# Bidirectional selective state-space scan with a top-1 mixture of experts

A Trainium2 kernel in Tile, and a series of changes to it. Each change is traced through the code, then its result is given.

The kernel treats every (batch, direction) pair as a unit and runs 16 scan states per unit, one per loop step, over two 128-channel halves of length 512. ScalarE forms the decays and copies PSUM out, TensorE projects, transposes and sums the states, VectorE runs the scans, and GpSimd multiplies by C and shares the routing with VectorE. The dictionary `plan` attaches the preparation of the next unit, the conclusion of the previous one and the expert layer to a step and a kind; within a step "ev" and "ev2" are issued before the scans and "dv", "pe" and "pe2" after them. PSUM is shared as four slots in `ps_b` for scan inputs and most of unit 0's preparation, two in `ps_mm` for everything else passing through, and one in `ps_y` for the state sum. Waits follow from tile accesses in code order, and a tile must obtain a slot of its tag before its first write.

## The inputs

The reference program's inputs, by name, type and shape:

~~~text
L0_attn_x: float32 [8, 512, 128]
L0_attn_ln_g: float32 [128]
L0_attn_ln_b: float32 [128]
L0_attn_combine_w: float32 [128, 256]
L0_attn_combine_b: float32 [128]
L0_attn_f_in_w: float32 [512, 128]
L0_attn_f_conv_w: float32 [256, 4]
L0_attn_f_conv_b: float32 [256]
L0_attn_f_x_w: float32 [40, 256]
L0_attn_f_dt_w: float32 [256, 8]
L0_attn_f_dt_b: float32 [256]
L0_attn_f_A_log: float32 [256, 16]
L0_attn_f_D: float32 [256]
L0_attn_f_out_w: float32 [128, 256]
L0_attn_b_in_w: float32 [512, 128]
L0_attn_b_conv_w: float32 [256, 4]
L0_attn_b_conv_b: float32 [256]
L0_attn_b_x_w: float32 [40, 256]
L0_attn_b_dt_w: float32 [256, 8]
L0_attn_b_dt_b: float32 [256]
L0_attn_b_A_log: float32 [256, 16]
L0_attn_b_D: float32 [256]
L0_attn_b_out_w: float32 [128, 256]
L0_ffn_router_w: float32 [8, 128]
L0_ffn_gate_w: float32 [8, 352, 128]
L0_ffn_up_w: float32 [8, 352, 128]
L0_ffn_down_w: float32 [8, 128, 352]
~~~

## The kernel

This version passes the check below.

~~~python
from collections import defaultdict
from contextlib import ExitStack
from types import SimpleNamespace
import concourse.bass as bass
import concourse.tile as tile
from concourse import mybir
from concourse._compat import with_exitstack
from concourse.masks import make_identity
F32 = mybir.dt.float32
BF16 = mybir.dt.bfloat16
I32 = mybir.dt.int32
AF = mybir.ActivationFunctionType
ALU = mybir.AluOpType
AX = mybir.AxisListType
P = 128
EPS = 1e-5
DIRS = ("f", "b")
L, D, DI, R, NS, KC, E = 512, 128, 256, 8, 16, 4, 8
NH, NJ = DI // P, L // P
BY_ACT = tuple(sorted((1, 3, 5, 7, 9, 11, 13, 15, 14)))
FIRST_BY_ACT = (3, 5, 7, 11, 13, 15)
LAST_BY_ACT, LAST_C = (1, 3, 5, 7, 9, 11, 13, 15, 4, 6, 10, 12, 14), (11, 13, 15)
ROWS, ROW_C, ROW_DT = 3 * NS, 64, 96
NX = ROW_DT + R
def columns():
    at, n = {}, 0
    fields = [("ln_g", 1), ("ln_b", 1), ("rout", E)]
    for d in DIRS:
        fields += [
            ((d, k), w) for k, w in (
                ("in", 2 * DI), ("conv_w", NH * KC), ("conv_b", NH), ("A_log", NH * NS),
                ("D", NH), ("x", NH * NX),
            )
        ]
    for d in DIRS:
        fields.append(((d, "out"), DI))
    fields += [("comb", 2 * D), ("dt", 2 * DI), ("comb_b", D)]
    for k, w in fields:
        at[k] = slice(n, n + w)
        n += w
    return at, n
@with_exitstack
def block_kernel(ctx: ExitStack, tc: tile.TileContext, a: dict, out: bass.AP):
    nc = tc.nc
    x = a["x"]
    NB = x.shape[0]
    NT = NB * NJ
    NC = a["expert_w"].shape[2] // (3 * P)
    NK = NT + E - 1
    PS = bass.MemoryType.PSUM
    def pool(name, bufs, **k):
        return ctx.enter_context(tc.tile_pool(name=name, bufs=bufs, **k))
    const, big, tmp = pool("const", 1), pool("big", 1), pool("tmp", 1)
    two, stp, rep, ffn = pool("two", 2), pool("stp", 4), pool("rep", 6), pool("ffn", 4)
    ps_y, ps_b = pool("ps_y", 1, space=PS), pool("ps_b", 4, space=PS)
    ps_mm = pool("ps_mm", 2, space=PS)
    dram = pool("dram", 1, space=bass.MemoryType.DRAM)
    def mm(shape, name):
        return ps_mm.tile(shape, F32, tag="mm", name=name)
    def term(shape, name):
        return ps_b.tile(shape, F32, tag="b", name=name)
    xt = big.tile([P, NT, D], F32, name="xt")
    at, width = columns()
    pk = const.tile([P, width], F32, name="pk")
    cuts = [0, at["f", "conv_w"].start, at["b", "in"].start, at["f", "out"].start, width]
    for b in range(NB):
        nc.sync.dma_start(
            xt[:, b * NJ : (b + 1) * NJ, :], x[b].rearrange("(j p) h -> p j h", p=P)
        )
    for lo, hi in zip(cuts, cuts[1:]):
        nc.scalar.dma_start(pk[:, lo:hi], a["pack"][:, lo:hi])
    def halves(k, n):
        return pk[:, at[k]].rearrange("p (h n) -> p h n", n=n)
    rout = pk[:, at["rout"]]
    comb = halves("comb", D)
    comb_b = pk[0:1, at["comb_b"]]
    w = {}
    for i, d in enumerate(DIRS):
        w[d, "in"] = pk[:, at[d, "in"]]
        w[d, "out"] = pk[:, at[d, "out"]]
        w[d, "dt"] = halves("dt", DI)[ROW_DT : NX + 1, i, :]
        for k, n in (("conv_w", KC), ("conv_b", 1), ("A_log", NS), ("D", 1), ("x", NX)):
            w[d, k] = halves((d, k), n)
    eps = const.tile([P, 1], F32, name="eps")
    nc.gpsimd.memset(eps, EPS)
    ident = const.tile([P, P], F32, name="ident")
    make_identity(nc, ident)
    exch = const.tile([P, P], F32, name="exch")
    nc.gpsimd.memset(exch, 0.0)
    nc.gpsimd.affine_select(
        out=exch, in_=exch, compare_op=ALU.not_equal, fill=1.0,
        base=-(P - 1), pattern=[[1, P]], channel_multiplier=1,
    )
    cdt = const.tile([P, L], F32, name="cdt")
    nc.gpsimd.memset(cdt[ROW_DT:], 1.0)
    before = const.tile([P, P], F32, name="before")
    nc.gpsimd.memset(before, 1.0)
    nc.gpsimd.affine_select(
        out=before, in_=before, compare_op=ALU.is_gt, fill=0.0,
        base=0, pattern=[[1, P]], channel_multiplier=-1,
    )
    ones = const.tile([P, P], F32, name="ones")
    nc.gpsimd.memset(ones, 1.0)
    ramp = const.tile([P, NK + 1], F32, name="ramp")
    nc.gpsimd.iota(
        ramp, pattern=[[1, NK + 1]], base=0, channel_multiplier=0,
        allow_small_or_imprecise_dtypes=True,
    )
    steps = const.tile([P, NT], F32, name="steps")
    nc.gpsimd.tensor_scalar_mul(steps, ramp[:, :NT], float(P))
    begins = const.tile([P, E], F32, name="begins")
    nc.gpsimd.memset(begins, 0.0)
    desc = const.tile([P, E], F32, name="desc")
    nc.gpsimd.iota(
        desc, pattern=[[-1, E]], base=E, channel_multiplier=0,
        allow_small_or_imprecise_dtypes=True,
    )
    sel = const.tile([ROWS, NS, P], BF16, name="sel")
    empty = const.tile([P, D + 1], F32, name="empty")
    nc.gpsimd.memset(empty, 0.0)
    nc.gpsimd.iota(
        empty[:, D:], pattern=[[0, 1]], base=NT * P, channel_multiplier=1,
        allow_small_or_imprecise_dtypes=True,
    )
    def weights(d):
        A = const.tile([P, NH, NS], F32, name=f"{d}_A")
        nc.scalar.activation(A, w[d, "A_log"], AF.Exp)
        nc.scalar.mul(A, A, -1.0)
        w[d, "A"] = A
        dd = const.tile([P, NH, P], F32, name=f"{d}_dd")
        for h in range(NH):
            nc.gpsimd.tensor_scalar_mul(dd[:, h, :], ident, w[d, "D"][:, h, :])
        w[d, "dd"] = dd
    def selector():
        nothing = const.tile([P, 1], F32, name="nothing")
        nc.vector.memset(nothing, 0.0)
        for k in range(3):
            nc.gpsimd.affine_select(
                out=sel,
                in_=sel if k else nothing[:ROWS].unsqueeze(2).to_broadcast([ROWS, NS, P]), compare_op=ALU.not_equal, fill=1.0,
                base=-k * NS, pattern=[[-1, NS], [0, P]], channel_multiplier=1,
            )
    def project_weights(d, di):
        mo = const.tile([P, NH, D], F32, name=f"{d}_mo")
        p = mm([P, NH, D], f"pm_{d}")
        for h in range(NH):
            nc.tensor.matmul(
                p[:, h, :], w[d, "out"][:, h * P : (h + 1) * P], comb[:, di, :],
                start=True, stop=True,
            )
        w[d, "mo"] = mo
        return lambda: nc.scalar.copy(mo, p)
    mv = const.tile([P, NT, 2], F32, name="mv")
    rs = const.tile([P, NT], F32, name="rs")
    rs2 = const.tile([P, NT], F32, name="rs2")
    var = const.tile([P, NT], F32, name="var")
    nw = const.tile([P, NT], F32, name="nw")
    xn = {}
    more = const.tile([P, NT], F32, name="more")
    less = const.tile([P, NT], F32, name="less")
    both = const.tile([P, NT], F32, name="both")
    off = const.tile([P, NT], F32, name="off")
    def stats(t):
        st = two.tile([P, 6], F32, tag="st", name=f"st_{t}", bufs=4)
        nc.vector.bn_stats(st, xt[:, t, :])
        nc.vector.bn_aggr(mv[:, t, :], st)
    def inverse_root(dst, src, bias):
        nc.scalar.activation(dst, src, AF.Ln, bias=bias)
        nc.scalar.activation(dst, dst, AF.Exp, scale=-0.5)
    def newton(eng, dst, src, tmp_):
        eng.tensor_mul(tmp_, dst, dst)
        eng.tensor_mul(tmp_, tmp_, src)
        eng.tensor_scalar(tmp_, tmp_, -0.5, 1.5, ALU.mult, ALU.add)
        eng.tensor_mul(dst, dst, tmp_)
    def roots(lo, hi):
        k = slice(lo, hi)
        eng = nc.gpsimd if lo else nc.vector
        eng.tensor_scalar_add(var[:, k], mv[:, k, 1], EPS)
        yield
        inverse_root(rs[:, k], mv[:, k, 1], eps)
        yield
        newton(eng, rs[:, k], var[:, k], nw[:, k])
        eng.tensor_mul(less[:, k], mv[:, k, 0], rs[:, k])
        eng.tensor_scalar_mul(less[:, k], less[:, k], -1.0)
        eng.tensor_scalar_add(more[:, k], rs[:, k], 1.0)
        eng.tensor_mul(var[:, k], rs[:, k], rs[:, k])
        eng.tensor_mul(var[:, k], var[:, k], mv[:, k, 1])
        eng.tensor_scalar_add(var[:, k], var[:, k], EPS)
        yield
        inverse_root(rs2[:, k], var[:, k], 0.0)
        yield
        newton(eng, rs2[:, k], var[:, k], nw[:, k])
        eng.tensor_mul(both[:, k], rs[:, k], rs2[:, k])
        eng.tensor_mul(off[:, k], less[:, k], rs2[:, k])
    def first_norm(t):
        if t % 8 == 0:
            xn[t // 8] = ffn.tile([P, 8, D + 1], F32, tag="we", name=f"xn_{t}", bufs=5)
            nc.gpsimd.iota(
                xn[t // 8][:, :, D], pattern=[[P, 8]], base=t * P, channel_multiplier=1,
                allow_small_or_imprecise_dtypes=True,
            )
        dst = xn[t // 8][:, t % 8, :D]
        if t >= NJ and t % 2:
            nc.gpsimd.tensor_scalar(
                dst, xt[:, t, :], rs[:, t : t + 1], less[:, t : t + 1], ALU.mult, ALU.add
            )
        else:
            nc.scalar.activation(
                dst, xt[:, t, :], AF.Identity, bias=less[:, t : t + 1], scale=rs[:, t : t + 1]
            )
    GROUP = 4
    M = {}
    def logits(b):
        if b == 0:
            room = ffn.tile([P, GROUP * NC * P], F32, tag="g", name="room", bufs=1)
            for i, k in enumerate(("pl", "hot", "num", "rank")):
                M[k] = room[:, i * NT * E : (i + 1) * NT * E]
            M["past"] = room[:, 4 * NT * E :]
            for k in ("pl", "hot", "rank"):
                M[k] = M[k].rearrange("p (t e) -> p t e", e=E)
        p = M["pt", b] = mm([P, L], f"pt_{b}")
        for j in range(NJ):
            nc.tensor.transpose(
                p[:, j * P : (j + 1) * P], xn[b // 2][:, b % 2 * NJ + j, :D], ident
            )
    def turned(b):
        M["xnT", b] = two.tile([P, L], F32, name=f"xnT_{b}", tag="xnT", bufs=1)
        nc.scalar.copy(M["xnT", b], M["pt", b])
    def logits_mm(b):
        p = M["pl", b] = mm([P, NJ, E], f"pl_{b}")
        for j in range(NJ):
            nc.tensor.matmul(
                p[:, j, :], M["xnT", b][:, j * P : (j + 1) * P], rout, start=True, stop=True
            )
    def logits_end(b):
        nc.scalar.copy(M["pl"][:, b * NJ : (b + 1) * NJ, :], M["pl", b])
    def arrange():
        pl = M["pl"]
        def largest(src):
            mx = mm([P, NT], "mx")
            nc.vector.tensor_reduce(mx, src, AX.X, ALU.max)
            return mx.unsqueeze(2).to_broadcast([P, NT, E])
        hot = M["hot"]
        nc.vector.tensor_tensor(hot, pl, largest(pl), ALU.is_equal)
        yield
        nc.gpsimd.tensor_mul(hot, hot, desc.unsqueeze(1).to_broadcast([P, NT, E]))
        yield
        nc.vector.tensor_tensor(hot, hot, largest(hot), ALU.is_equal)
        yield
        flat = hot.rearrange("p t e -> p (t e)")
        p = mm([P, 2, NT, E], "p_rank")
        for i, m in enumerate((before, ones)):
            nc.tensor.matmul(
                p[:, i].rearrange("p t e -> p (t e)"), m, flat, start=True, stop=True
            )
        yield
        num, rank = M["num"].rearrange("p (e t) -> p e t", e=E), M["rank"]
        nc.scalar.copy(num, p[:, 1].rearrange("p t e -> p e t"))
        nc.scalar.copy(rank, p[:, 0])
        yield
        run = M["pl"].rearrange("p t e -> p (t e)").rearrange("p (e t) -> p e t", e=E)
        for e in range(E):
            nc.vector.tensor_tensor_scan(
                run[:, e, :], ones[:, :NT], p[:, 1, :, e], 0.0, ALU.mult, ALU.add
            )
        yield
        small = mm([P, 3, E], "small")
        count, tiles, ends = (small[:, i] for i in range(3))
        nc.vector.tensor_copy(count, run[:, :, NT - 1])
        over = M["past"][:, : E * NT].rearrange("p (e t) -> p e t", e=E)
        nc.vector.tensor_tensor(
            over, count.unsqueeze(2).to_broadcast([P, E, NT]),
            steps.unsqueeze(1).to_broadcast([P, E, NT]), ALU.is_gt,
        )
        nc.vector.tensor_reduce(tiles, over, AX.X, ALU.add)
        nc.vector.tensor_tensor_scan(ends, ones[:, :E], tiles, 0.0, ALU.mult, ALU.add)
        n = E - 1
        nc.vector.tensor_scalar_mul(begins[:, 1:], ends[:, :n], float(P))
        past = M["past"][:, : (NK + 1) * n].rearrange("p (k e) -> p k e", e=n)
        nc.vector.tensor_tensor(
            past, ramp.unsqueeze(2).to_broadcast([P, NK + 1, n]),
            ends[:, :n].unsqueeze(1).to_broadcast([P, NK + 1, n]), ALU.is_ge,
        )
        whose = const.tile([P, NK + 1], F32, name="whose")
        nc.vector.tensor_reduce(whose, past, AX.X, ALU.add)
        M["whose"] = const.tile([P, NK + 1], I32, name="whose_i")
        yield
        nc.gpsimd.tensor_copy(M["whose"], whose)
        nc.gpsimd.tensor_sub(run, run, num)
        nc.gpsimd.tensor_add(run, run, begins.unsqueeze(2).to_broadcast([P, E, NT]))
        nc.gpsimd.tensor_add(rank, rank, run.rearrange("p e t -> p t e"))
        nc.gpsimd.tensor_mul(rank, rank, hot)
        yield
        mx = const.tile([P, NT], F32, name="mx")
        nc.vector.tensor_reduce(mx, rank, AX.X, ALU.add)
        yield
        M["row"] = const.tile([P, NT], I32, name="row_i")
        nc.gpsimd.tensor_copy(M["row"], mx)
    sorted_in = dram.tile([NK * P, D + 1], F32, name="sorted_in")
    by_token = dram.tile([(NT + 1) * P, D], F32, name="by_token")
    def clear(k):
        n = min(GROUP, NK - k)
        nc.sync.dma_start(
            sorted_in[k * P : (k + n) * P, :].rearrange("(k p) h -> p k h", p=P),
            empty.unsqueeze(1).to_broadcast([P, n, D + 1]),
        )
    def scatter(t):
        i = nc.gpsimd.indirect_dma_start(
            sorted_in[:, :], bass.IndirectOffsetOnAxis(ap=M["row"][:, t : t + 1], axis=0),
            xn[t // 8][:, t % 8, :], None,
        )
        tc.add_to_no_dep_group("scatter", i.ins)
    T, G = {}, {}
    def expert_load(k):
        e = nc.sync.value_load(M["whose"][0:1, k : k + 1], min_val=0, max_val=E - 1)
        T[k] = ffn.tile([P, 3, NC, P], F32, tag="we", name=f"we_{k}", bufs=5)
        nc.sync.dma_start(
            T[k].rearrange("p g c i -> p (g c i)"),
            a["expert_w"][bass.ds(e, 1), :, :].rearrange("o p k -> p (o k)"),
        )
    def rows_of(ks, t):
        return t[ks[0] * P : (ks[-1] + 1) * P, :].rearrange("(k p) h -> p k h", p=P)
    def tokens_load(ks):
        t = G[ks[0], "x"] = ffn.tile(
            [P, GROUP, D + 1], F32, tag="xe", name=f"xe_{ks[0]}", bufs=1
        )
        nc.sync.dma_start(t[:, : len(ks), :], rows_of(ks, sorted_in))
    def expert_in(ks):
        p = G[ks[0], "p"] = mm([P, GROUP, P], f"pxe_{ks[0]}")
        for i in range(len(ks)):
            nc.tensor.transpose(p[:, i, :], G[ks[0], "x"][:, i, :D], ident)
    def expert_in_end(ks):
        t = ffn.tile([P, GROUP, P], F32, tag="xeT", name=f"xeT_{ks[0]}", bufs=1)
        nc.scalar.copy(t[:, : len(ks)], G[ks[0], "p"][:, : len(ks)])
        G[ks[0], "xT"] = t
        G[ks[0], "to"] = two.tile([P, GROUP], I32, tag="to", name=f"to_{ks[0]}")
        nc.gpsimd.tensor_copy(G[ks[0], "to"][:, : len(ks)], G[ks[0], "x"][:, : len(ks), D])
    def pieces(ks, b):
        return range(4 * b, min(4 * b + 4, len(ks) * NC))
    def expert_mm(ks, b, which):
        p = G[ks[0], which, b] = mm([P, 4, P], f"pg_{ks[0]}{which}{b}")
        for q in pieces(ks, b):
            i, c = divmod(q, NC)
            nc.tensor.matmul(
                p[:, q - 4 * b, :], T[ks[i]][:, which, c, :], G[ks[0], "xT"][:, i, :],
                start=True, stop=True,
            )
    def part_of_g(ks, b):
        q = pieces(ks, b)
        g = G[ks[0], "g"].rearrange("p k c i -> p (k c) i")
        return g[:, q[0] : q[-1] + 1], len(q)
    def expert_gate_end(ks, b):
        if b == 0:
            G[ks[0], "g"] = ffn.tile(
                [P, GROUP, NC, P], F32, tag="g", name=f"g_{ks[0]}", bufs=1
            )
        g, n = part_of_g(ks, b)
        nc.scalar.copy(g, G[ks[0], 0, b][:, :n])
    def expert_silu(ks):
        g = G[ks[0], "g"][:, : len(ks)]
        nc.scalar.activation(g, g, AF.Silu)
    def expert_up_end(ks, b):
        g, n = part_of_g(ks, b)
        nc.vector.tensor_mul(g, g, G[ks[0], 1, b][:, :n])
    def expert_down(ks, part):
        if part == 0:
            G[ks[0], "p"] = mm([P, GROUP, D], f"pde_{ks[0]}")
        p = G[ks[0], "p"]
        for i, k in list(enumerate(ks))[2 * part : 2 * part + 2]:
            for c in range(NC):
                nc.tensor.matmul(
                    p[:, i, :], G[ks[0], "g"][:, i, c, :], T[k][:, 2, c, :],
                    start=(c == 0), stop=(c == NC - 1),
                )
    def expert_down_end(ks):
        ye = ffn.tile([P, GROUP, D], F32, tag="ye", name=f"ye_{ks[0]}", bufs=1)
        nc.scalar.copy(ye[:, : len(ks)], G[ks[0], "p"][:, : len(ks)])
        G[ks[0], "y"] = ye
    def send(ks, i):
        d = nc.gpsimd.indirect_dma_start(
            by_token[:, :],
            bass.IndirectOffsetOnAxis(ap=G[ks[0], "to"][:, i : i + 1], axis=0),
            G[ks[0], "y"][:, i, :], None,
        )
        tc.add_to_no_dep_group("send", d.ins)
    def fetch(b):
        t = G["out", b] = ffn.tile(
            [P, NJ, D], F32, tag=("xe", "xeT", "ye")[b % 3], name=f"moe_{b}", bufs=1
        )
        nc.sync.dma_start(
            t, by_token[b * L : (b + 1) * L, :].rearrange("(j p) h -> p j h", p=P)
        )
    def fetch_end(b):
        xs = xt[:, b * NJ : (b + 1) * NJ, :]
        nc.gpsimd.tensor_add(xs, xs, G["out", b])
    units = [(b, d) for b in range(NB) for d in DIRS]
    S = {}
    C = [{} for _ in units]
    def prepare(v):
        b, d = units[v]
        eng = nc.gpsimd if v else nc.vector
        here = v in (1, 3, 4, 5)
        ends_log = v in (4, 5)
        bank = mm if v else term
        c = C[v]
        cw, cb = w[d, "conv_w"], w[d, "conv_b"]
        def norm():
            S[b] = tmp.tile([P, NJ, D], F32, tag="xm", name=f"xm_{b}")
            for j in range(NJ):
                t = b * NJ + j
                nc.scalar.activation(
                    S[b][:, j, :], xt[:, t, :], AF.Identity,
                    bias=off[:, t : t + 1], scale=both[:, t : t + 1],
                )
        def residual():
            for t in range(b * NJ, (b + 1) * NJ):
                nc.gpsimd.tensor_scalar(
                    xt[:, t, :], xt[:, t, :], more[:, t : t + 1], less[:, t : t + 1],
                    ALU.mult, ALU.add,
                )
        def turn():
            p = c["p"] = bank([P, L], f"ptm_{v}")
            for j in range(NJ):
                dst = p[:, j * P : (j + 1) * P]
                if d == "f":
                    nc.tensor.transpose(dst, S[b][:, j, :], ident)
                else:
                    nc.tensor.matmul(dst, S[b][:, NJ - 1 - j, :], exch, start=True, stop=True)
        def turn_end():
            c["xin"] = tmp.tile([P, L], F32, name=f"xin_{v}", tag="xin")
            nc.scalar.activation(
                c["xin"], c["p"], AF.Identity, bias=pk[:, at["ln_b"]], scale=pk[:, at["ln_g"]]
            )
        def inner(h):
            p = c["pi", h] = bank([P, L], f"pi_{v}{h}")
            nc.tensor.matmul(
                p, w[d, "in"][:, h * P : (h + 1) * P], c["xin"], start=True, stop=True
            )
        def inner_end(h):
            if h == 0:
                c["acc"] = tmp.tile([P, NH, L], F32, tag="q", name=f"acc_{v}")
            nc.scalar.activation(
                c["acc"][:, h, :], c["pi", h], AF.Identity,
                bias=cb[:, h, :], scale=cw[:, h, KC - 1 : KC],
            )
        def conv(hs=range(NH)):
            for k in range(1, KC):
                for h in hs:
                    nc.vector.scalar_tensor_tensor(
                        c["acc"][:, h, k:], c["pi", h][:, : L - k],
                        cw[:, h, KC - 1 - k : KC - k], c["acc"][:, h, k:], ALU.mult, ALU.add,
                    )
        def gates(k):
            p = c["pz", k] = bank([P, 2, DI], f"pz_{v}{k}")
            for j in range(2):
                t = (k * 2 + j) * P
                nc.tensor.matmul(
                    p[:, j, :], c["xin"][:, t : t + P], w[d, "in"][:, DI:],
                    start=True, stop=True,
                )
        def silu():
            c["z"] = two.tile([P, NJ, DI], F32, tag="z", name=f"z_{v}")
            c["u"] = two.tile([P, NH, L], F32, tag="u", name=f"u_{v}")
            for h in range(NH):
                nc.scalar.activation(c["u"][:, h, :], c["acc"][:, h, :], AF.Silu)
            for k in range(2):
                nc.scalar.activation(c["z"][:, 2 * k : 2 * k + 2, :], c["pz", k], AF.Silu)
        def after_silu():
            nc.scalar.preload_act_table_set("natural_log_exp_and_others")
        def proj():
            p = c["px"] = bank([P, L], f"px_{v}")
            for h in range(NH):
                nc.tensor.matmul(
                    p[:NX], w[d, "x"][:, h, :], c["u"][:, h, :],
                    start=(h == 0), stop=(h == NH - 1),
                )
        def tokens_b():
            p = c["pbt"] = bank([P, NJ, NS], f"pbt_{v}")
            for j in range(NJ):
                nc.tensor.transpose(
                    p[:, j, :], cdt[:NS, j * P : (j + 1) * P], ident[:NS, :NS]
                )
        def proj_end():
            nc.scalar.copy(cdt[:NX], c["px"][:NX])
            c["cd"] = dram.tile([NS, L], F32, tag="cd", name=f"cd_{v}", bufs=3)
            nc.sync.dma_start(c["cd"], cdt[ROW_C : ROW_C + NS])
            c["bc"] = two.tile([ROWS, L], BF16, tag="bc", name=f"bc_{v}")
            c["rest"] = tmp.tile([2 * NS, L], F32, tag="rest", name=f"rest_{v}")
            nc.scalar.copy(c["bc"], c["px"][:ROWS])
        def tokens_b_end():
            c["bt"] = two.tile([P, NJ, NS], F32, tag="bt", name=f"bt_{v}")
            nc.scalar.copy(c["bt"], c["pbt"])
        def split(k):
            m = (2 - k) * NS
            src = c["rest"] if k else cdt
            eng.tensor_sub(c["rest"][:m], src[:m], c["bc"][:m])
        def split_end(k):
            m = (2 - k) * NS
            nc.scalar.copy(c["bc"][:m], c["rest"][:m])
        def steps_of(h):
            p = c["pd", h] = bank([P, L], f"pd_{v}{h}")
            nc.tensor.matmul(
                p, w[d, "dt"][:, h * P : (h + 1) * P], cdt[ROW_DT : NX + 1],
                start=True, stop=True,
            )
        def size(h):
            if h == 0:
                c["q"] = tmp.tile([P, NH, L], F32, tag="q", name=f"q_{v}")
            nc.scalar.activation(c["q"][:, h, :], c["pd", h], AF.Abs)
        def powers(k=slice(0, NH)):
            if k.start == 0:
                c["ln"] = tmp.tile([P, NH, L], F32, tag="yt", name=f"ln_{v}")
            q = c["q"][:, k]
            nc.scalar.activation(q, q, AF.Exp, scale=-1.0)
            nc.scalar.activation(c["ln"][:, k], q, AF.Ln, bias=1.0)
        def lost(k=slice(0, NH)):
            if k.start == 0:
                c["w"] = tmp.tile([P, NH, L], F32, tag="w", name=f"w_{v}")
            if v == 0:
                nc.vector.tensor_scalar(
                    c["w"][:, k], c["q"][:, k], 1.0, 1.0, ALU.add, ALU.subtract
                )
            else:
                nc.vector.scalar_tensor_tensor(
                    c["w"], c["q"], 1.0,
                    c["one"].unsqueeze(2).to_broadcast([P, NH, L]), ALU.add, ALU.subtract,
                )
        def one():
            c["one"] = mm([P, 1], f"one_{v}")
            nc.tensor.matmul(c["one"], ones[0:1, :], ones[0:1, 0:1], start=True, stop=True)
        def log1p(k=slice(0, NH)):
            x, y = c["w"][:, k], c["ln"][:, k]
            eng.tensor_sub(x, c["q"][:, k], x)
            if not ends_log:
                eng.tensor_add(x, x, y)
        def delta(h):
            if h == 0:
                c["delta"] = two.tile([P, NH, L], F32, tag="delta", name=f"delta_{v}")
                c["du"] = two.tile([P, NH, L], F32, tag="du", name=f"du_{v}")
            p, dst = c["pd", h], c["delta"][:, h, :]
            nc.vector.scalar_tensor_tensor(
                p if here else dst, p, 0.0, c["w"][:, h, :], ALU.max, ALU.add
            )
            if ends_log:
                nc.vector.tensor_add(p, p, c["ln"][:, h, :])
            if here:
                nc.vector.tensor_mul(c["du"][:, h, :], p, c["u"][:, h, :])
                nc.scalar.copy(dst, p)
        def times_u(h):
            if not here:
                eng.tensor_mul(c["du"][:, h, :], c["delta"][:, h, :], c["u"][:, h, :])
        def tokens_du(h):
            p = c["pdu", h] = mm([P, NJ, P], f"pdu_{v}{h}")
            for j in range(NJ):
                nc.tensor.transpose(
                    p[:, j, :], c["du"][:, h, j * P : (j + 1) * P], ident
                )
        def tokens_du_end(h):
            if h == 0:
                c["dut"] = two.tile([P, NJ, DI], F32, tag="dut", name=f"dut_{v}")
            nc.scalar.copy(c["dut"][:, :, h * P : (h + 1) * P], c["pdu", h])
        do = lambda f, *k: lambda: f(*k)
        if v == 0:
            return SimpleNamespace(**{
                k: f for k, f in locals().items() if callable(f)
            })
        first = [(-4 if v == 2 else -6, "ev2", norm), (0, "ev", residual)] if d == "f" else []
        return first + [
            (-1, "pe", turn), (0, "ev", turn_end),
            (0, "pe", do(inner, 0)), (0, "pe", do(inner, 1)),
            (1, "ev", do(inner_end, 0)), (1, "ev", do(inner_end, 1)),
            (2, "dv", conv),
            (2, "pe", do(gates, 0)), (2, "pe", do(gates, 1)),
            (3, "ev2", silu), (3, "ev2", after_silu),
            (4, "pe", proj), (5, "ev", proj_end),
            (5, "pe", tokens_b), (6, "ev", tokens_b_end),
            (6, "pe", do(steps_of, 0)), (6, "pe", do(steps_of, 1)),
            (7, "ev", do(size, 0)), (7, "ev", do(size, 1)),
            (6, "ev", do(split, 0)), (8, "ev2", do(split_end, 0)),
            (9, "ev2", do(split, 1)), (11, "ev2", do(split_end, 1)),
            (7, "ev", powers), (7, "pe0", one), (8, "dv", lost), (9, "ev", log1p),
            (10, "pe", do(steps_of, 0)), (11, "dv", do(delta, 0)),
            (11, "pe", do(steps_of, 1)), (12, "dv", do(delta, 1)),
            (12, "ev", do(times_u, 0)), (13, "ev", do(times_u, 1)),
            (12, "pe", do(tokens_du, 0)), (13, "ev", do(tokens_du_end, 0)),
            (13, "pe", do(tokens_du, 1)), (14, "ev", do(tokens_du_end, 1)),
        ]
    K = defaultdict(dict)
    NSTEP = len(units) * NS
    def part(s):
        u, n = divmod(s, NS)
        return units[u], n, C[u], K[s]
    def by_act(s):
        sets = {0: FIRST_BY_ACT, len(units) - 1: LAST_BY_ACT}
        return s % NS in sets.get(s // NS, BY_ACT)
    def c_in_psum(s):
        return s >= NSTEP - NS and s % NS in LAST_C
    def decay(s):
        if s >= NSTEP:
            return
        (b, d), n, c, k = part(s)
        k["dA"] = stp.tile([P, NH, L], F32, tag="dA", name=f"dA_{s}")
        for h in range(NH):
            nc.scalar.activation(
                k["dA"][:, h, :], c["delta"][:, h, :], AF.Exp,
                scale=w[d, "A"][:, h, n : n + 1],
            )
        if c_in_psum(s):
            return
        k["cs"] = rep.tile([P, L], F32, tag="cs", name=f"cs_{s}")
        nc.sync.dma_start(k["cs"], c["cd"][n : n + 1, :].to_broadcast([P, L]))
    def scaled(s):
        if s >= NSTEP or not by_act(s):
            return
        _, n, c, k = part(s)
        k["dbt"] = two.tile([P, NJ, DI], F32, tag="dbt", name=f"dbt_{s}")
        for j in range(NJ):
            nc.scalar.activation(
                k["dbt"][:, j, :], c["dut"][:, j, :], AF.Copy,
                scale=c["bt"][:, j, n : n + 1],
            )
    def spread(s, h):
        if s >= NSTEP:
            return
        _, n, c, k = part(s)
        k["b", h] = ps_b.tile([P, L], F32, tag="b", name=f"b_{s}{h}")
        if by_act(s):
            for j in range(NJ):
                nc.tensor.transpose(
                    k["b", h][:, j * P : (j + 1) * P],
                    k["dbt"][:, j, h * P : (h + 1) * P], ident,
                )
        elif h == 0:
            nc.tensor.matmul(k["b", 0], sel[:, n, :], c["bc"], start=True, stop=True)
    def product(s, h):
        if s >= NSTEP or by_act(s):
            return
        _, n, c, k = part(s)
        nc.vector.tensor_mul(k["b", h], c["du"][:, h, :], k["b", 0])
    def scan(s, h):
        _, n, c, k = part(s)
        if h == 0:
            k["hs"] = stp.tile([P, NH, L], F32, tag="hs", name=f"hs_{s}", bufs=6)
        nc.vector.tensor_tensor_scan(
            k["hs"][:, h, :], k["dA"][:, h, :], k["b", h], 0.0, ALU.mult, ALU.add
        )
    def spread_c(s):
        if s >= NSTEP or not c_in_psum(s):
            return
        n, k = s % NS, K[s]
        k["cs"] = mm([P, L], f"c_{s}")
        row = slice(ROW_C, ROW_C + NS)
        nc.tensor.matmul(
            k["cs"], ident[row, ROW_C + n : ROW_C + n + 1].to_broadcast([NS, P]), cdt[row],
            start=True, stop=True,
        )
    def times_c(s):
        k = K[s]
        if c_in_psum(s):
            for h in range(NH):
                nc.vector.tensor_mul(k["hs"][:, h, :], k["hs"][:, h, :], k["cs"])
        else:
            nc.gpsimd.tensor_mul(
                k["hs"], k["hs"], k["cs"].unsqueeze(1).to_broadcast([P, NH, L])
            )
    def sum_up(s):
        if not 0 <= s < NSTEP:
            return
        (b, d), n, c, k = part(s)
        if n == 0:
            c["py"] = ps_y.tile([P, NJ, DI], F32, tag="y", name=f"py_{s}")
        def add_up(j, h, block, weight, **kw):
            nc.tensor.matmul(
                c["py"][:, j, h * P : (h + 1) * P],
                block[:, h, j * P : (j + 1) * P], weight, skip_group_check=True, **kw,
            )
        for h in range(NH):
            for j in range(NJ):
                add_up(
                    j, h, k["hs"], ident, is_transpose=True,
                    start=(n == 0 and j % (NJ // 2) == 0 and h == 0), stop=(n == NS - 1),
                )
        if 0 <= n - 5 < NJ * NH:
            j, h = divmod(n - 5, NH)
            add_up(j, h, c["u"], w[d, "dd"][:, h, :], start=False, stop=False)
        del K[s]
    def conclude(v):
        b, d = units[v]
        c = C[v]
        def gate(ks=range(0, NJ, 2)):
            if "yt" not in c:
                c["yt"] = tmp.tile([P, NJ, DI], F32, tag="yt", name=f"yt_{v}")
            for k in ks:
                nc.vector.tensor_mul(
                    c["yt"][:, k : k + 2], c["py"][:, k : k + 2], c["z"][:, k : k + 2]
                )
        def turned(dst, j, h):
            if d == "f":
                nc.tensor.transpose(dst, c["yt"][:, j, h * P : (h + 1) * P], ident)
            else:
                nc.tensor.matmul(
                    dst, c["yt"][:, NJ - 1 - j, h * P : (h + 1) * P], exch,
                    start=True, stop=True,
                )
        def block(y, h, j):
            return y[:, h, j, :] if len(y.shape) == 4 else y[:, h, j * P : (j + 1) * P]
        def back(h):
            p = c["pyb", h] = mm([P, L], f"pyb_{v}{h}")
            for j in range(NJ):
                turned(p[:, j * P : (j + 1) * P], j, h)
        def back_end(h):
            if h == 0:
                c["y"] = tmp.tile([P, NH, L], F32, tag="y", name=f"y_{v}")
            nc.scalar.copy(c["y"][:, h, :], c["pyb", h])
        def project(js=range(NJ), whole=True):
            if whole or js[0] == 0:
                c["po"] = mm([P, NJ, D], f"po_{v}_{js[0]}")
            p = c["po"]
            for j in js:
                for h in range(NH):
                    nc.tensor.matmul(
                        p[:, j, :], block(c["y"], h, j), w[d, "mo"][:, h, :],
                        start=(h == 0 and (d == "b" or j == js[0])),
                        stop=(d == "b" and h == NH - 1), skip_group_check=(d == "f"),
                    )
            if d == "f":
                nc.tensor.matmul(
                    p[:, js[0] : js[-1] + 1, :], ones[0:1, :],
                    comb_b.unsqueeze(1).to_broadcast([1, len(js), D]),
                    start=False, stop=True, skip_group_check=True,
                )
        def total(js=range(NJ)):
            xs = xt[:, b * NJ + js[0] : b * NJ + js[-1] + 1, :]
            nc.vector.tensor_add(xs, c["po"][:, js[0] : js[-1] + 1], xs)
        def by_pairs():
            y = tmp.tile([P, NJ, NH, P], F32, tag="y", name=f"y_{v}")
            c["y"] = y.rearrange("p j h t -> p h j t")
            pairs = [range(k, k + 2) for k in range(0, NJ, 2)]
            for i, js in enumerate(pairs):
                gate((NJ - 2 - js[0],) if d == "b" else (js[0],))
                p = c["pyb", i] = mm([P, 2, NH, P], f"pyb_{v}{i}")
                for j in js:
                    for h in range(NH):
                        turned(p[:, j - js[0], h, :], j, h)
                copy = nc.scalar.copy if i == 0 else nc.vector.tensor_copy
                copy(y[:, js[0] : js[-1] + 1], p)
            for js in pairs:
                project(js)
                total(js)
                nc.sync.dma_start(
                    out[b].rearrange("(j p) h -> p j h", p=P)[:, js[0] : js[-1] + 1, :],
                    xt[:, b * NJ + js[0] : b * NJ + js[-1] + 1, :],
                )
        if v == len(units) - 1:
            return [(2, "dv", by_pairs)]
        do = lambda f, *k: lambda: f(*k)
        return [
            (2, "dv", gate),
            (3, "pe2", do(back, 0)), (4, "ev", do(back_end, 0)),
            (4, "pe2", do(back, 1)), (5, "ev", do(back_end, 1)),
            (7, "pe", do(project, range(2), False)),
            (8, "pe", do(project, range(2, NJ), False)), (9, "dv", total),
        ]
    def store(b):
        nc.sync.dma_start(
            out[b].rearrange("(j p) h -> p j h", p=P), xt[:, b * NJ : (b + 1) * NJ, :]
        )
    plan = defaultdict(list)
    def add(step, kind, f):
        plan[step, kind].append(f)
    def run(step, kind):
        for f in plan.pop((step, kind), ()):
            f()
    first = prepare(0)
    for v in range(1, len(units)):
        for n, kind, f in prepare(v):
            add((v - 1) * NS + n, kind, f)
    for v in range(len(units)):
        for n, kind, f in conclude(v):
            add((v + 1) * NS + n, kind, f)
    XN = (0, 9, 11, 13, NS, NS + 4, NS + 7, NS + 9)
    for t in range(NJ, NT):
        add(XN[t // NJ], "ev2", lambda t=t: first_norm(t))
    for t in range(NJ):
        add(0, "ev2", lambda t=t: first_norm(t))
    add(1, "ev", first.residual)
    add(3, "ev2", lambda: weights("b"))
    for b in range(NB):
        m = (7, 10, 12, 14, NS + 2, NS + 8, NS + 9, NS + 11)[b]
        add(m, "pe2", lambda b=b: logits(b))
        add(m + 1, "ev2", lambda b=b: turned(b))
        m = (8, 11, 13, 15, NS + 5, NS + 9, NS + 10, NS + 12)[b]
        add(m, "pe2", lambda b=b: logits_mm(b))
        add(m + 1, "ev2", lambda b=b: logits_end(b))
    o = NS + 13
    order_of = arrange()
    for i, kind in (
        (0, "dv"), (1, "ev"), (1, "dv"), (1, "pe2"), (2, "ev2"), (2, "dv"),
        (3, "dv"), (4, "ev"), (4, "dv"), (5, "ev"),
    ):
        add(o + i, kind, lambda: next(order_of, None))
    for i in range(NT):
        add(o + 6 + i * 37 // NT, "ev", lambda i=i: scatter(i))
    begin = 4
    groups = [list(range(k, min(k + GROUP, NK))) for k in range(0, NK, GROUP)]
    for g, ks in enumerate(groups):
        o = (begin + g) * NS
        for i, k in enumerate(ks):
            add(o + (10, 12, 12, 13)[i], "ev", lambda k=k: expert_load(k))
        for b in range(-(-len(ks) * NC // 4)):
            m = o + (13, 14, 14)[b]
            add(m, "pe2", lambda ks=ks, b=b: expert_mm(ks, b, 0))
            add(m + 1, "ev", lambda ks=ks, b=b: expert_gate_end(ks, b))
            m = o + NS + (3, 8, 9)[b]
            add(m, "pe2" if b else "pe0", lambda ks=ks, b=b: expert_mm(ks, b, 1))
            add(m + 1, "dv", lambda ks=ks, b=b: expert_up_end(ks, b))
        add(o + 9, "ev", lambda ks=ks: tokens_load(ks))
        add(o + 12, "pe2", lambda ks=ks: expert_in(ks))
        add(o + 13, "ev", lambda ks=ks: expert_in_end(ks))
        add(o + NS + 3, "ev", lambda ks=ks: expert_silu(ks))
        for h in range(2):
            add(o + NS + 10 + h, "pe2", lambda ks=ks, h=h: expert_down(ks, h))
        add(o + NS + 12, "late", lambda ks=ks: expert_down_end(ks))
        for i in range(len(ks)):
            at_ = 2 * NS + 2 + i // 2 if g < len(groups) - 1 else NS + 13 + i
            add(o + at_, "ev2", lambda ks=ks, i=i: send(ks, i))
    o = (begin + len(groups)) * NS + NS + 1
    for b in range(NB):
        add(o + b, "ev", lambda b=b: fetch(b))
        add(o + 3 + b, "ev", lambda b=b: fetch_end(b))
        if b < NB - 1:
            add(max(o + 4 + b, (2 * b + 2) * NS + 10), "ev", lambda b=b: store(b))
    for k in range(0, NK, GROUP):
        add(3 + k // GROUP, "ev", lambda k=k: clear(k))
    for t in range(NJ):
        stats(t)
    nc.scalar.preload_act_table_set("natural_log_exp_and_others")
    for _ in roots(0, NJ):
        pass
    weights("f")
    selector()
    ends = [project_weights(d, di) for di, d in enumerate(DIRS)]
    first.norm()
    first.turn()
    first.turn_end()
    for end in ends:
        end()
    for t in range(NJ, 5 * NJ):
        stats(t)
    for h in range(NH):
        first.inner(h)
        first.inner_end(h)
        first.conv((h,))
    for h in range(NH):
        first.gates(h)
    for t in range(5 * NJ, NT):
        stats(t)
    rest_of = roots(NJ, NT)
    first.silu()
    first.after_silu()
    next(rest_of)
    first.proj()
    first.proj_end()
    first.tokens_b()
    next(rest_of)
    first.split(0)
    first.split_end(0)
    next(rest_of)
    AHEAD = 3
    for h in range(NH):
        k = slice(h, h + 1)
        first.steps_of(h)
        first.size(h)
        first.powers(k)
        if h == 0:
            first.split(1)
            first.split_end(1)
            first.tokens_b_end()
        first.lost(k)
        first.log1p(k)
        first.delta(h)
        first.times_u(h)
    for _ in rest_of:
        pass
    for h in range(NH):
        spread(0, h)
    decay(0)
    product(0, 1)
    product(0, 0)
    for h in range(NH):
        first.tokens_du(h)
    decay(1)
    for h in range(NH):
        first.tokens_du_end(h)
    scaled(1)
    for h in range(NH):
        spread(1, h)
    decay(2)
    scaled(2)
    run(-1, "pe")
    for s in range(NSTEP + 3):
        run(s, "ev")
        run(s, "ev2")
        decay(s + AHEAD)
        scaled(s + 3)
        run(s, "late")
        if s < NSTEP:
            scan(s, 0)
            product(s + 1, 1)
            product(s + 1, 0)
            spread(s + 2, 0)
            scan(s, 1)
            times_c(s)
        if s % NS != 2:
            sum_up(s - 3)
        if s % NS == 1:
            sum_up(s - 2)
        run(s, "pe0")
        if s < NSTEP:
            spread(s + 2, 1)
        spread_c(s + 1)
        run(s, "dv")
        run(s, "pe")
        run(s, "pe2")
    assert not plan
def kernel(**inputs):
    import numpy as np
    import concourse.bacc as bacc
    from concourse.bass_utils import run_bass_kernel_spmd
    pre, ff = "L0_attn_", "L0_ffn_"
    src = {"x": inputs[pre + "x"]}
    dtype = src["x"].dtype
    at, width = columns()
    pack = np.zeros((P, width), dtype)
    def put(key, v):
        pack[:, at[key]] = np.asarray(v).reshape(P, -1)
    def by_half(v):
        v = np.asarray(v)
        return v.reshape(NH, P, -1).transpose(1, 0, 2)
    put("ln_g", inputs[pre + "ln_g"])
    put("ln_b", inputs[pre + "ln_b"])
    put("rout", np.asarray(inputs[ff + "router_w"]).T)
    put("comb", np.asarray(inputs[pre + "combine_w"]).T.reshape(2, P, D).transpose(1, 0, 2))
    for i, d in enumerate(DIRS):
        v = {k: np.asarray(inputs[f"{pre}{d}_{k}"]) for k in (
            "in_w", "conv_w", "conv_b", "x_w", "dt_w", "dt_b", "A_log", "D", "out_w"
        )}
        put((d, "in"), v["in_w"].T)
        for k in ("conv_w", "conv_b", "A_log", "D"):
            put((d, k), by_half(v[k]))
        put((d, "out"), v["out_w"])
        xw = np.zeros((DI, NX), dtype)
        for k in range(3):
            xw[:, k * NS : (k + 1) * NS] = v["x_w"][R : R + NS].T
        xw[:, ROW_C : ROW_C + NS] = v["x_w"][R + NS :].T
        xw[:, ROW_DT:] = v["x_w"][:R].T
        put((d, "x"), by_half(xw))
        c = slice(at["dt"].start + i * DI, at["dt"].start + (i + 1) * DI)
        pack[ROW_DT:NX, c] = v["dt_w"].T
        pack[NX, c] = v["dt_b"]
    pack[0, at["comb_b"]] = inputs[pre + "combine_b"]
    src["pack"] = pack
    gate, up, down = (np.asarray(inputs[ff + k]) for k in ("gate_w", "up_w", "down_w"))
    n_e, I, H = gate.shape
    n = -(-I // P)
    ew = np.zeros((n_e, P, 3, n, P), gate.dtype)
    ew[:, :, 0].reshape(n_e, P, n * P)[..., :I] = gate.transpose(0, 2, 1)
    ew[:, :, 1].reshape(n_e, P, n * P)[..., :I] = up.transpose(0, 2, 1)
    for c in range(n):
        piece = down[:, :, c * P : (c + 1) * P].transpose(0, 2, 1)
        ew[:, : piece.shape[1], 2, c] = piece
    src["expert_w"] = ew.reshape(n_e, P, -1)
    nc = bacc.Bacc("TRN2", target_bir_lowering=False, num_devices=1)
    arrays, aps = {}, {}
    for name, v in src.items():
        arrays[f"in_{name}"] = v = np.ascontiguousarray(v)
        aps[name] = nc.dram_tensor(
            f"in_{name}", v.shape, mybir.dt.from_np(v.dtype), kind="ExternalInput"
        ).ap()
    out = nc.dram_tensor("out", src["x"].shape, F32, kind="ExternalOutput").ap()
    with tile.TileContext(nc, schedule_with_timeline_sim=True) as tc:
        with tc.manual_schedule():
            block_kernel(tc, aps, out)
    r = run_bass_kernel_spmd(nc, [arrays], core_ids=[0])
    return r.results[0]["out"]
~~~

## The check

Each version is built for the chip and then run in the instruction-level simulator with its race detector on. The run must end, and the outputs must be finite and agree with the reference within bounds. A version can fail by a data race (a PSUM bank conflict among them), a semaphore race, a deadlock, NaN or inf, wrong values, a read of memory that it has not written, or a refusal by the build. The simulator fills memory that was never written with NaN and refuses most reads of bytes that still belong to an earlier tile. Tile gives a tile its slot at its first write; tiles of one tag take their slots in the order in which the code first writes them, while other ready work may be reordered; a deadlock over slots is found when the kernel is built.

## Change 1, to the kernel above

~~~diff
--- before.py
+++ after.py
@@ -17,9 +17,9 @@
 DIRS = ("f", "b")
 L, D, DI, R, NS, KC, E = 512, 128, 256, 8, 16, 4, 8
 NH, NJ = DI // P, L // P
-BY_ACT = tuple(sorted((1, 3, 5, 7, 9, 11, 13, 15, 14)))
+BY_ACT = (1, 3, 5, 7, 9, 11, 13, 15)
 FIRST_BY_ACT = (3, 5, 7, 11, 13, 15)
-LAST_BY_ACT, LAST_C = (1, 3, 5, 7, 9, 11, 13, 15, 4, 6, 10, 12, 14), (11, 13, 15)
+LAST_BY_ACT, LAST_C = BY_ACT + (4, 6, 10, 12, 14), (11, 13, 15)
 ROWS, ROW_C, ROW_DT = 3 * NS, 64, 96
 NX = ROW_DT + R
 def columns():
@@ -475,7 +475,13 @@
                     start=(h == 0), stop=(h == NH - 1),
                 )
         def tokens_b():
-            p = c["pbt"] = bank([P, NJ, NS], f"pbt_{v}")
+            both_ = bank([P, NJ * NS + 1], f"pbt_{v}")
+            p = c["pbt"] = both_[:, : NJ * NS].rearrange("p (j n) -> p j n", n=NS)
+            c["one"] = both_[:, NJ * NS :]
+            if v:
+                nc.tensor.matmul(
+                    c["one"], ones[0:1, :], ones[0:1, 0:1], start=True, stop=True
+                )
             for j in range(NJ):
                 nc.tensor.transpose(
                     p[:, j, :], cdt[:NS, j * P : (j + 1) * P], ident[:NS, :NS]
@@ -570,15 +576,15 @@
             (0, "pe", do(inner, 0)), (0, "pe", do(inner, 1)),
             (1, "ev", do(inner_end, 0)), (1, "ev", do(inner_end, 1)),
             (2, "dv", conv),
-            (2, "pe", do(gates, 0)), (2, "pe", do(gates, 1)),
-            (3, "ev2", silu), (3, "ev2", after_silu),
-            (4, "pe", proj), (5, "ev", proj_end),
-            (5, "pe", tokens_b), (6, "ev", tokens_b_end),
+            (3, "pe", do(gates, 0)), (3, "pe", do(gates, 1)),
+            (4, "ev2", silu), (4, "ev2", after_silu),
+            (5, "pe", proj), (6, "ev", proj_end),
+            (7, "pe", tokens_b), (8, "ev", tokens_b_end),
             (6, "pe", do(steps_of, 0)), (6, "pe", do(steps_of, 1)),
             (7, "ev", do(size, 0)), (7, "ev", do(size, 1)),
-            (6, "ev", do(split, 0)), (8, "ev2", do(split_end, 0)),
-            (9, "ev2", do(split, 1)), (11, "ev2", do(split_end, 1)),
-            (7, "ev", powers), (7, "pe0", one), (8, "dv", lost), (9, "ev", log1p),
+            (7, "ev", do(split, 0)), (9, "ev2", do(split_end, 0)),
+            (10, "ev2", do(split, 1)), (12, "ev2", do(split_end, 1)),
+            (7, "ev", powers), (8, "dv", lost), (9, "ev", log1p),
             (10, "pe", do(steps_of, 0)), (11, "dv", do(delta, 0)),
             (11, "pe", do(steps_of, 1)), (12, "dv", do(delta, 1)),
             (12, "ev", do(times_u, 0)), (13, "ev", do(times_u, 1)),
@@ -811,13 +817,13 @@
             m = o + (13, 14, 14)[b]
             add(m, "pe2", lambda ks=ks, b=b: expert_mm(ks, b, 0))
             add(m + 1, "ev", lambda ks=ks, b=b: expert_gate_end(ks, b))
-            m = o + NS + (3, 8, 9)[b]
-            add(m, "pe2" if b else "pe0", lambda ks=ks, b=b: expert_mm(ks, b, 1))
+            m = o + NS + (4, 5, 8)[b]
+            add(m, "pe2", lambda ks=ks, b=b: expert_mm(ks, b, 1))
             add(m + 1, "dv", lambda ks=ks, b=b: expert_up_end(ks, b))
         add(o + 9, "ev", lambda ks=ks: tokens_load(ks))
         add(o + 12, "pe2", lambda ks=ks: expert_in(ks))
         add(o + 13, "ev", lambda ks=ks: expert_in_end(ks))
-        add(o + NS + 3, "ev", lambda ks=ks: expert_silu(ks))
+        add(o + NS + 4, "ev", lambda ks=ks: expert_silu(ks))
         for h in range(2):
             add(o + NS + 10 + h, "pe2", lambda ks=ks, h=h: expert_down(ks, h))
         add(o + NS + 12, "late", lambda ks=ks: expert_down_end(ks))
@@ -915,7 +921,6 @@
             sum_up(s - 3)
         if s % NS == 1:
             sum_up(s - 2)
-        run(s, "pe0")
         if s < NSTEP:
             spread(s + 2, 1)
         spread_c(s + 1)
~~~

State 14 leaves BY_ACT, gates through split_end(1) mostly move a step later, tokens_b also writes c["one"] into its bank, the second expert_mm pass is rescheduled on "pe2", expert_silu runs a step later, and "pe0" goes. Two things are to be checked: whether ps_mm's two slots suffice for pz and pyb with back_end(0) issued before silu, and whether c["one"] stays 1.0 until lost reads it.

`prepare(2)` and `conclude(0)` both count from NS = 16. `gates` therefore runs in (19, "pe"), `back(0)` in (19, "pe2"), `back_end(0)` in (20, "ev") and `silu` in (20, "ev2"). For v = 2 `bank` is `mm`, so pz_20 and pz_21 take both slots of `ps_mm`, and only `silu` reads them. `back(0)` then needs a third slot for pyb_00.

`back_end(0)` and `silu` both run on ScalarE, whose queue is strict FIFO by the Trainium skill (PSUM — Partial Sum Buffer). `silu` stands behind the copy of `back_end(0)`, the copy waits for the transposes into pyb_00, the transposes wait for a slot, and both slots wait for `silu`. Two slots against three live tiles closes the circle.

`c["one"]` is column 64 of a 65-column tile, 260 bytes of one bank. The four transposes write columns 0 to 63 and leave its data alone. The tile stays held from (7, "pe") until `lost` reads it in (8, "dv"), so 1.0 would survive. The build stops at pyb_00.

Verdict: it deadlocks.

Result: the version deadlocked.

~~~text
DeadlockException: Deadlock detected!
Tile pyb_00_1185 (needed by I-1186, InstMatmult from kernel.py::705) is waiting for a slot of tag 'mm' of pool 'ps_mm' (bufs=2); all of that tag's slots are held by pz_20_1179, pz_21_1182.
If the tiles on a line above must be live at the same time, raise bufs= for their tag or give some of them another tag.
  line 986, in kernel: with tile.TileContext(nc, schedule_with_timeline_sim=True) as tc:
~~~

## Change 2, to the kernel above

~~~diff
--- before.py
+++ after.py
@@ -17,9 +17,9 @@
 DIRS = ("f", "b")
 L, D, DI, R, NS, KC, E = 512, 128, 256, 8, 16, 4, 8
 NH, NJ = DI // P, L // P
-BY_ACT = tuple(sorted((1, 3, 5, 7, 9, 11, 13, 15, 14)))
+BY_ACT = (1, 3, 5, 7, 9, 11, 13, 15)
 FIRST_BY_ACT = (3, 5, 7, 11, 13, 15)
-LAST_BY_ACT, LAST_C = (1, 3, 5, 7, 9, 11, 13, 15, 4, 6, 10, 12, 14), (11, 13, 15)
+LAST_BY_ACT, LAST_C = BY_ACT + (4, 6, 10, 12, 14), (11, 13, 15)
 ROWS, ROW_C, ROW_DT = 3 * NS, 64, 96
 NX = ROW_DT + R
 def columns():
@@ -475,7 +475,13 @@
                     start=(h == 0), stop=(h == NH - 1),
                 )
         def tokens_b():
-            p = c["pbt"] = bank([P, NJ, NS], f"pbt_{v}")
+            both_ = bank([P, NJ * NS + 1], f"pbt_{v}")
+            p = c["pbt"] = both_[:, : NJ * NS].rearrange("p (j n) -> p j n", n=NS)
+            c["one"] = both_[:, NJ * NS :]
+            if v:
+                nc.tensor.matmul(
+                    c["one"], ones[0:1, :], ones[0:1, 0:1], start=True, stop=True
+                )
             for j in range(NJ):
                 nc.tensor.transpose(
                     p[:, j, :], cdt[:NS, j * P : (j + 1) * P], ident[:NS, :NS]
@@ -525,9 +531,6 @@
                     c["w"], c["q"], 1.0,
                     c["one"].unsqueeze(2).to_broadcast([P, NH, L]), ALU.add, ALU.subtract,
                 )
-        def one():
-            c["one"] = mm([P, 1], f"one_{v}")
-            nc.tensor.matmul(c["one"], ones[0:1, :], ones[0:1, 0:1], start=True, stop=True)
         def log1p(k=slice(0, NH)):
             x, y = c["w"][:, k], c["ln"][:, k]
             eng.tensor_sub(x, c["q"][:, k], x)
@@ -570,15 +573,15 @@
             (0, "pe", do(inner, 0)), (0, "pe", do(inner, 1)),
             (1, "ev", do(inner_end, 0)), (1, "ev", do(inner_end, 1)),
             (2, "dv", conv),
-            (2, "pe", do(gates, 0)), (2, "pe", do(gates, 1)),
-            (3, "ev2", silu), (3, "ev2", after_silu),
-            (4, "pe", proj), (5, "ev", proj_end),
-            (5, "pe", tokens_b), (6, "ev", tokens_b_end),
+            (3, "pe", do(gates, 0)), (3, "pe", do(gates, 1)),
+            (4, "ev2", silu), (4, "ev2", after_silu),
+            (5, "pe", proj), (6, "ev", proj_end),
+            (7, "pe", tokens_b), (8, "ev", tokens_b_end),
             (6, "pe", do(steps_of, 0)), (6, "pe", do(steps_of, 1)),
             (7, "ev", do(size, 0)), (7, "ev", do(size, 1)),
-            (6, "ev", do(split, 0)), (8, "ev2", do(split_end, 0)),
-            (9, "ev2", do(split, 1)), (11, "ev2", do(split_end, 1)),
-            (7, "ev", powers), (7, "pe0", one), (8, "dv", lost), (9, "ev", log1p),
+            (7, "ev", do(split, 0)), (9, "ev2", do(split_end, 0)),
+            (10, "ev2", do(split, 1)), (12, "ev2", do(split_end, 1)),
+            (7, "ev", powers), (8, "dv", lost), (9, "ev", log1p),
             (10, "pe", do(steps_of, 0)), (11, "dv", do(delta, 0)),
             (11, "pe", do(steps_of, 1)), (12, "dv", do(delta, 1)),
             (12, "ev", do(times_u, 0)), (13, "ev", do(times_u, 1)),
@@ -811,13 +814,13 @@
             m = o + (13, 14, 14)[b]
             add(m, "pe2", lambda ks=ks, b=b: expert_mm(ks, b, 0))
             add(m + 1, "ev", lambda ks=ks, b=b: expert_gate_end(ks, b))
-            m = o + NS + (3, 8, 9)[b]
-            add(m, "pe2" if b else "pe0", lambda ks=ks, b=b: expert_mm(ks, b, 1))
+            m = o + NS + (4, 5, 8)[b]
+            add(m, "pe2", lambda ks=ks, b=b: expert_mm(ks, b, 1))
             add(m + 1, "dv", lambda ks=ks, b=b: expert_up_end(ks, b))
         add(o + 9, "ev", lambda ks=ks: tokens_load(ks))
         add(o + 12, "pe2", lambda ks=ks: expert_in(ks))
         add(o + 13, "ev", lambda ks=ks: expert_in_end(ks))
-        add(o + NS + 3, "ev", lambda ks=ks: expert_silu(ks))
+        add(o + NS + 4, "ev", lambda ks=ks: expert_silu(ks))
         for h in range(2):
             add(o + NS + 10 + h, "pe2", lambda ks=ks, h=h: expert_down(ks, h))
         add(o + NS + 12, "late", lambda ks=ks: expert_down_end(ks))
~~~

State 14 leaves BY_ACT, one() is deleted in favour of a column in tokens_b's tile, gates through split_end(1) mostly move a step later, and expert_silu and the second expert_mm pass are rescheduled. Two things are to be checked: whether c["one"] keeps its value through tokens_b's transposes until lost, and whether back(0) can obtain a ps_mm slot when silu, which releases pz, is issued after back_end(0).

`tokens_b` writes `both_`, NJ * NS + 1 = 65 fp32 columns, inside one 2 KiB bank. For v > 0 a one-row matmul of `ones` puts 1.0 into column 64 on all 128 partitions, and the four transposes then write columns 0 to 63. A start flag clears written bits, not data, and nothing later accumulates onto column 64. `lost` reads it in (8, "dv"), after `tokens_b` in (7, "pe"), and the view `c["one"]` keeps the slot until then. Unit 0 uses the immediate branch of `lost`. The value holds.

`ps_mm` has two slots. At step NS + 3 = 19, "pe" runs `gates(0)` and `gates(1)` of unit 2, which fill both with pz_20 and pz_21. "pe2" of the same step runs `back(0)` of unit 0, whose tile pyb_00 needs a slot.

At step 20, "ev" issues `back_end(0)` and "ev2" issues `silu`, both to ScalarE, which runs in issue order. pyb_00 needs `silu` to finish with a pz tile, `silu` needs the copy in front of it to finish, and that copy needs pyb_00. No other instruction frees either slot, so the build deadlocks.

Verdict: it deadlocks.

Result: the version deadlocked.

~~~text
DeadlockException: Deadlock detected!
Tile pyb_00_1185 (needed by I-1186, InstMatmult from kernel.py::702) is waiting for a slot of tag 'mm' of pool 'ps_mm' (bufs=2); all of that tag's slots are held by pz_20_1179, pz_21_1182.
If the tiles on a line above must be live at the same time, raise bufs= for their tag or give some of them another tag.
  line 984, in kernel: with tile.TileContext(nc, schedule_with_timeline_sim=True) as tc:
~~~

## Change 3, to the kernel above

~~~diff
--- before.py
+++ after.py
@@ -17,7 +17,7 @@
 DIRS = ("f", "b")
 L, D, DI, R, NS, KC, E = 512, 128, 256, 8, 16, 4, 8
 NH, NJ = DI // P, L // P
-BY_ACT = tuple(sorted((1, 3, 5, 7, 9, 11, 13, 15, 14)))
+BY_ACT = tuple(sorted((1, 3, 5, 7, 9, 11, 13, 15, 0)))
 FIRST_BY_ACT = (3, 5, 7, 11, 13, 15)
 LAST_BY_ACT, LAST_C = (1, 3, 5, 7, 9, 11, 13, 15, 4, 6, 10, 12, 14), (11, 13, 15)
 ROWS, ROW_C, ROW_DT = 3 * NS, 64, 96
~~~

In BY_ACT, used by all units but the first and last, state 0 replaces state 14, so state 0 goes through scaled and transposes and state 14 through the sel matmul and product. Two things are to be checked: whether both tokens_du_end copies into dut precede scaled's read for state 0, and whether dbt's two slots serve the consecutive states 15, 0 and 1.

`scaled(s + 3)` is called in step s after "ev" and "ev2". For state 0 of unit 1, s + 3 = 16, so it runs in step 13. `prepare(1)` counts from step 0: `tokens_du_end(0)` is in (13, "ev") and `tokens_du_end(1)` in (14, "ev"). Each copies one half, `h * P : (h + 1) * P`, of the 256 columns of `dut`.

`scaled(16)` reads `c["dut"][:, j, :]`, all 256 columns for each of the four j. Columns 0 to 127 were written earlier in step 13. Columns 128 to 255 are written a step later in code order, so no dependency makes the read wait for that copy. The tile dut_1 is the second of its tag in a pool of two slots, so its upper half has never been written when ScalarE reads it.

`dbt` for states 15, 16 and 17 is written in steps 12, 13 and 14, and `spread` reads each one step after its write. dbt_17 takes the slot of dbt_15, whose transposes were issued in step 13, so two slots serve. The unwritten half of `dut` decides.

Verdict: it reads memory that it has not written, or goes out of bounds.

Result: the version read memory that it had not written, or went out of bounds.

~~~text
RuntimeError: Attempt to read data for sbuf tensor dut_1_912 (id: 151) accessed memory that's partially uninitialized
~~~

## Change 4, to the kernel above

~~~diff
--- before.py
+++ after.py
@@ -17,9 +17,9 @@
 DIRS = ("f", "b")
 L, D, DI, R, NS, KC, E = 512, 128, 256, 8, 16, 4, 8
 NH, NJ = DI // P, L // P
-BY_ACT = tuple(sorted((1, 3, 5, 7, 9, 11, 13, 15, 14)))
+BY_ACT = (1, 3, 5, 7, 9, 11, 13, 15)
 FIRST_BY_ACT = (3, 5, 7, 11, 13, 15)
-LAST_BY_ACT, LAST_C = (1, 3, 5, 7, 9, 11, 13, 15, 4, 6, 10, 12, 14), (11, 13, 15)
+LAST_BY_ACT, LAST_C = BY_ACT + (4, 6, 10, 12, 14), (11, 13, 15)
 ROWS, ROW_C, ROW_DT = 3 * NS, 64, 96
 NX = ROW_DT + R
 def columns():
@@ -817,7 +817,7 @@
         add(o + 9, "ev", lambda ks=ks: tokens_load(ks))
         add(o + 12, "pe2", lambda ks=ks: expert_in(ks))
         add(o + 13, "ev", lambda ks=ks: expert_in_end(ks))
-        add(o + NS + 3, "ev", lambda ks=ks: expert_silu(ks))
+        add(o + NS + 4, "ev", lambda ks=ks: expert_silu(ks))
         for h in range(2):
             add(o + NS + 10 + h, "pe2", lambda ks=ks, h=h: expert_down(ks, h))
         add(o + NS + 12, "late", lambda ks=ks: expert_down_end(ks))
~~~

State 14 leaves BY_ACT, so the middle units form it with the sel matmul and product, LAST_BY_ACT is respelled with the same members, and expert_silu moves one step later. Two things are to be checked: whether expert_silu still rewrites g before the first expert_up_end multiplies into it, and whether ps_b's four slots are released in time with state 14 formed by product.

`expert_gate_end` fills `g` at o + 14 and o + 15, and `expert_silu` now rewrites it in (o + NS + 4, "ev"). The first `expert_up_end` is at m + 1 = o + NS + 4 under "dv". Each step calls `run(s, "ev")` before `run(s, "dv")`, so the multiplication follows the activation in code order and waits for its write. `expert_down` reads `g` only from o + NS + 10.

State 14 now gets its first `ps_b` tile from the `sel` matmul in the step that scans state 12, and its second at the first write in `product`, one step later. In the former, `scan(s, 0)` comes before `spread(s + 2, 0)`; live are one tile of 12, two of 13 and one of 14, which is four. `scan(s, 1)` then frees the last of 12. One step later `scan(s, 0)` frees one of 13 before the second tile of 14, which makes three, and the first tile of 15 makes four. The second tile of 15 follows `scan(s, 1)` of state 13, which frees a slot for it.

`product(s + 1, 1)` precedes `product(s + 1, 0)`, so tile 0 is read before it is overwritten. Both places hold.

Verdict: it passes the check.

Result: the version passed the check.

## Change 5, on top of change 4

~~~diff
--- before.py
+++ after.py
@@ -287,11 +287,12 @@
         yield
         nc.gpsimd.tensor_copy(M["whose"], whose)
         nc.gpsimd.tensor_sub(run, run, num)
-        nc.gpsimd.tensor_add(run, run, begins.unsqueeze(2).to_broadcast([P, E, NT]))
+        nc.gpsimd.tensor_sub(tiles, ends, tiles)
+        nc.gpsimd.tensor_scalar_mul(tiles, tiles, float(P))
+        nc.gpsimd.tensor_add(run, run, tiles.unsqueeze(2).to_broadcast([P, E, NT]))
         nc.gpsimd.tensor_add(rank, rank, run.rearrange("p e t -> p t e"))
         nc.gpsimd.tensor_mul(rank, rank, hot)
         yield
-        mx = const.tile([P, NT], F32, name="mx")
         nc.vector.tensor_reduce(mx, rank, AX.X, ALU.add)
         yield
         M["row"] = const.tile([P, NT], I32, name="row_i")
@@ -578,7 +579,7 @@
             (7, "ev", do(size, 0)), (7, "ev", do(size, 1)),
             (6, "ev", do(split, 0)), (8, "ev2", do(split_end, 0)),
             (9, "ev2", do(split, 1)), (11, "ev2", do(split_end, 1)),
-            (7, "ev", powers), (7, "pe0", one), (8, "dv", lost), (9, "ev", log1p),
+            (7, "ev", powers), (7, "pe", one), (8, "dv", lost), (9, "ev", log1p),
             (10, "pe", do(steps_of, 0)), (11, "dv", do(delta, 0)),
             (11, "pe", do(steps_of, 1)), (12, "dv", do(delta, 1)),
             (12, "ev", do(times_u, 0)), (13, "ev", do(times_u, 1)),
@@ -811,13 +812,13 @@
             m = o + (13, 14, 14)[b]
             add(m, "pe2", lambda ks=ks, b=b: expert_mm(ks, b, 0))
             add(m + 1, "ev", lambda ks=ks, b=b: expert_gate_end(ks, b))
-            m = o + NS + (3, 8, 9)[b]
-            add(m, "pe2" if b else "pe0", lambda ks=ks, b=b: expert_mm(ks, b, 1))
+            m = o + NS + (3, 5, 8)[b]
+            add(m, "pe2", lambda ks=ks, b=b: expert_mm(ks, b, 1))
             add(m + 1, "dv", lambda ks=ks, b=b: expert_up_end(ks, b))
         add(o + 9, "ev", lambda ks=ks: tokens_load(ks))
         add(o + 12, "pe2", lambda ks=ks: expert_in(ks))
         add(o + 13, "ev", lambda ks=ks: expert_in_end(ks))
-        add(o + NS + 4, "ev", lambda ks=ks: expert_silu(ks))
+        add(o + NS + 3, "ev", lambda ks=ks: expert_silu(ks))
         for h in range(2):
             add(o + NS + 10 + h, "pe2", lambda ks=ks, h=h: expert_down(ks, h))
         add(o + NS + 12, "late", lambda ks=ks: expert_down_end(ks))
@@ -915,7 +916,6 @@
             sum_up(s - 3)
         if s % NS == 1:
             sum_up(s - 2)
-        run(s, "pe0")
         if s < NSTEP:
             spread(s + 2, 1)
         spread_c(s + 1)
~~~

The run offsets in arrange now come from tiles and ends on GpSimd instead of begins, the const tile mx is no longer allocated there, "pe0" work moves to "pe" and "pe2", and expert_silu and expert_mm steps shift. Two things are to be checked: whether mx names an allocated tile where rank is reduced into it, and whether tiles and ends lie in memory that GpSimd can access.

`mx = const.tile([P, NT], F32, name="mx")` was the only binding of `mx` in `arrange`; the other `mx` is local to `largest`. After the deletion, `nc.vector.tensor_reduce(mx, rank, AX.X, ALU.add)` uses an unbound name. That is a fault, but the line belongs to the ninth section of the generator, scheduled in (o + 4, "dv") with o = NS + 13 = 29. The GpSimd lines are the eighth section, in (33, "ev"), and step 33 runs "ev" first.

`count, tiles, ends` are slices of `small`, and `small = mm([P, 3, E], "small")` comes from `ps_mm`, a PSUM pool. In the version it starts from, only VectorE touches them, and `begins`, an SBUF tile, carries the offsets to GpSimd.

Now `nc.gpsimd.tensor_sub(tiles, ends, tiles)` has both inputs and its output in PSUM. The Trainium skill (PSUM — Partial Sum Buffer) says that GpSimd cannot touch PSUM and that even VectorE may take only one tensor input from it. The two earlier GpSimd lines of the section use SBUF, so construction stops at this subtraction, before `mx` is reached.

Verdict: the build refuses it.

Result: the version was refused by the build.

~~~text
AssertionError: tensor_tensor: in0 and in1 cannot both be in PSUM; an instruction reads at most one non-scalar input from PSUM (copy one to SBUF first)
  line 903, in block_kernel: run(s, "ev")
  line 774, in run: f()
  line 802, in <lambda>: add(o + i, kind, lambda: next(order_of, None))
  line 290, in arrange: nc.gpsimd.tensor_sub(tiles, ends, tiles)
~~~
